# A change to a kernel

A Trainium2 kernel in raw Bass. Each change is traced through the code before it is run; then its result is given, and at the end why.

## The inputs

From the reference program:

~~~python
kernel_name = 'mk_xattn_ffn_d4_seqx_r4_8c924f'
~~~

The reference program's inputs, by name, type and shape:

~~~text
x: float32 [2, 1024, 256]
ctx_1024: float32 [2, 77, 256]
mask_BxS2_bf0: bool [2, 77]
mask_Bx1xSxS2_fk0: float32 [2, 1, 1024, 77]
L0_xattn_Wq: float32 [256, 256]
L0_xattn_bq: float32 [256]
L0_xattn_Wk: float32 [256, 256]
L0_xattn_bk: float32 [256]
L0_xattn_Wv: float32 [256, 256]
L0_xattn_bv: float32 [256]
L0_xattn_Wo: float32 [256, 256]
L0_xattn_bo: float32 [256]
L0_ffn_kernel: bfloat16 [256, 256]
L0_ffn_input_scale: float32 [1]
L0_ffn_kernel_scale: float32 [1]
L0_ffn_bias: bfloat16 [256]
L1_xattn_Wq: float32 [1024, 256]
L1_xattn_Wk: float32 [1024, 256]
L1_xattn_Wv: float32 [1024, 256]
L1_xattn_Wu: float32 [256, 1024]
L1_xattn_bu: float32 [256]
L1_xattn_qn_w: float32 [64]
L1_xattn_qn_b: float32 [64]
L1_xattn_kn_w: float32 [64]
L1_xattn_kn_b: float32 [64]
L1_ffn_router_w: float32 [8, 256]
L1_ffn_w1: float32 [8, 1024, 256]
L1_ffn_w2: float32 [8, 256, 1024]
L2_xattn_w1: float32 [256, 1024]
L2_xattn_b1: float32 [1024]
L2_xattn_w2: float32 [1024, 256]
L2_xattn_b2: float32 [256]
L2_xattn_g1: float32 [256]
L2_xattn_beta1: float32 [256]
L2_xattn_g2: float32 [256]
L2_xattn_beta2: float32 [256]
L2_xattn_g3: float32 [256]
L2_xattn_beta3: float32 [256]
L2_ffn_wg: float32 [256, 8]
L2_ffn_w1: float32 [8, 256, 512]
L2_ffn_w3: float32 [8, 256, 512]
L2_ffn_w2: float32 [8, 512, 256]
L3_xattn_Wq: float32 [256, 256]
L3_xattn_bq: float32 [256]
L3_xattn_Wk: float32 [256, 256]
L3_xattn_bk: float32 [256]
L3_xattn_Wv: float32 [256, 256]
L3_xattn_bv: float32 [256]
L3_xattn_Wo: float32 [256, 256]
L3_xattn_bo: float32 [256]
L3_ffn_clip_x: float32 [1]
L3_ffn_clip_down: float32 [1]
L3_ffn_w_gate: float32 [704, 256]
L3_ffn_w_up: float32 [704, 256]
L3_ffn_w_down: float32 [256, 704]
~~~

## The kernel

This version passes the check below. Parts that the changes do not touch are left out, as marked.

~~~python
from contextlib import ExitStack
import concourse.bass as bass
from concourse import mybir
F32 = mybir.dt.float32
F32R = mybir.dt.float32r
BF16 = mybir.dt.bfloat16
I32 = mybir.dt.int32
U8 = mybir.dt.uint8
ALU = mybir.AluOpType
ACT = mybir.ActivationFunctionType
AX = mybir.AxisListType
RMAX = bass.bass_isa.ReduceOp.max
P = 128
# ... lines 14 to 16 left out
NT = T // P
B = 2
G = 4
GT = G * P
NG = NT // G
KEYS = 77
H = 16
# ... lines 24 to 26 left out
BANK = 512
HB = BANK // KEYS
EPS = 1e-5
E = 8
class Shared:
    pass
WIDE = 64
WC = WIDE * H // P
CK = B * KEYS
PAIR = 2 * P
QUARTER = P // 4
NP = T // PAIR
class WideWeights:
    DVE_STEPS = 13
    def __init__(self, nc, ctx, i):
        def sb(name, shape, dt=F32):
            return ctx.enter_context(nc.sbuf_tensor("ww_" + name, shape, dt))
# ... lines 44 to 67 left out
    def centre(self, dve, step):
# ... lines 69 to 73 left out
        part = weights[step % 4 // 2][:, step % 2, :] if step < 4 else weights[(step - 1) % 4 // 2][:, (step - 1) % 2, :]
# ... lines 75 to 90 left out
class WideKeys:
# ... lines 92 to 95 left out
    CUT = (0, 14, 20, 26, 31, 36)
    def __init__(self, nc, k, w):
        self.nc, self.k, self.w = nc, k, w
    def allocate(self, ctx):
        def sb(name, shape, dt=F32):
            return ctx.enter_context(self.nc.sbuf_tensor("wk_" + name, shape, dt))
        self.kbd, self.kb, self.vw = sb("kbd", [P, B, HK]), sb("kb", [P, B, HK]), sb("vw", [P, B, FC, D])
    def begin(self, ctx, sem):
        def sb(name, shape, dt=F32):
            return ctx.enter_context(self.nc.sbuf_tensor("wk_" + name, shape, dt))
# ... lines 106 to 111 left out
        self.ps = ctx.enter_context(self.nc.psum_tensor("wk_ps", [P, 2, BANK], F32))
# ... lines 113 to 196 left out
    def scaled_keys(self, act):
# ... lines 198 to 200 left out
        for b in range(B):
            for half in range(2):
                rows = slice(half * WIDE, (half + 1) * WIDE)
                nc.scalar.activation(self.kbd[rows, b, :].rearrange("p (c j n) -> p c j n", c=WC, j=2)[:, :, half, :],
                                     self.kt[rows, :, b * KEYS:(b + 1) * KEYS], ACT.Identity, bias=cols[rows, 1:2],
                                     scale=cols[rows, 0:1]).then_inc(self.key_ready, 1)
# ... lines 207 to 227 left out
    def scale(self, dve, j):
# ... lines 229 to 234 left out
def wide_attention(nc, k, w, keys):
    scale, width = WIDE ** -0.5, 2 * KEYS
    with ExitStack() as ctx:
        def sb(name, shape, dt=F32):
            return ctx.enter_context(nc.sbuf_tensor("L1_" + name, shape, dt))
# ... lines 240 to 248 left out
        wide_select, quarter, part = sb("wide_select", [P, WC, QUARTER]), sb("quarter", [P, H]), sb("part", [P, PAIR])
# ... lines 250 to 252 left out
        ps = ctx.enter_context(nc.psum_tensor("L1_ps", [P, 8, BANK], F32))
# ... lines 254 to 268 left out
        for n in range(NT):
            pair, half = (n + 5) // 2, (n + 5) % 2
            if n % 2 == 1 and (n + 3) // 2 < NP:
                ring += [("part", (n + 3) // 2)]
# ... lines 273 to 278 left out
        place = {job: r for r, job in enumerate(ring)}
# ... lines 280 to 290 left out
        def _(pe):
            def turn_rows(t):
                r = place["row", t]
# ... lines 294 to 299 left out
            def queries(g, j):
                r = place["q", g, j]
# ... lines 302 to 304 left out
                for half in range(2):
                    cs = slice((2 * j + half) * P, (2 * j + half + 1) * P)
# ... lines 307 to 312 left out
            def squares_summed(g):
                r = place["part", g]
                pe.wait_ge(ring_taken, place["q", g, QJ - 1] + 1)
                pe.wait_ge(wide_select_ready, 2)
                ring_free(pe, r)
                for c in range(WC):
                    rows = slice(c % 4 * QUARTER, (c % 4 + 1) * QUARTER)
# ... lines 320 to 322 left out
            def variance(g):
                r = place["var", g]
                pe.wait_ge(ring_taken, place["part", g] + 1)
                pe.wait_ge(quarter_ready, 1)
                ring_free(pe, r)
                for u in range(2):
                    ins = nc.tensor.matmul(ring_bank(r)[:, u * H:(u + 1) * H], part[:, u * P:(u + 1) * P], quarter[:],
                                           start=True, stop=True)
                ins.then_inc(ring_psum, 1)
            def scores(n):
                b, g, us = n // BT, n // 2, slice(n % 2 * P, (n % 2 + 1) * P)
                if n:
                    pe.wait_ge(s_taken, 2 * n)
                if n % 2 == 0:
                    pe.wait_ge(ring_taken, place["q", g, QJ - 1] + 1)
# ... lines 338 to 341 left out
            def turn_probs(n, lo, hi):
                flat = s[:, n % 3].rearrange("p h n -> p (h n)")
                for f in range(lo, hi):
# ... lines 345 to 399 left out
        def _(act):
            def rows_turned(t):
                r = place["row", t]
# ... lines 403 to 408 left out
            def part_taken(g):
                r = place["part", g]
                act.wait_ge(ring_psum, r + 1)
                if g:
                    act.wait_ge(ring_psum, place["var", g - 1] + 1)
                nc.scalar.copy(part[:], ring_bank(r)[:, 0:PAIR]).then_inc(ring_taken, 1)
            def variance_taken(g):
                r = place["var", g]
# ... lines 417 to 420 left out
            def queries_taken(g, j):
                r = place["q", g, j]
                act.wait_ge(ring_psum, r + 1)
                src = ring_bank(r).rearrange("p (c n) -> p c n", c=2)
                nc.scalar.activation(qT[:, g % 2, 2 * j:2 * j + 2, :], src, ACT.Copy, scale=w.cols[:, 2:3])
# ... lines 426 to 499 left out
        def _(dve):
            chain = Chain(dve, dve_chain, 0, pad[:])
            def normalise(t):
                if t >= G:
                    dve.wait_ge(ring_psum, place["row", t - G] + 1)
                nc.vector.tensor_scalar(h[:, t % G, :], k.x[:, t, :], mv[:, t, 0:1], rstd[:, t:t + 1],
                                        ALU.subtract, ALU.mult).then_inc(h_ready, 1)
            def rows_rest(t):
                dve.wait_ge(ring_taken, place["row", t] + 1)
                if t >= 4:
                    dve.wait_ge(ring_psum, place["q", t // 2 - 2, QJ - 1] + 1)
                cs = slice(t % 2 * P, (t % 2 + 1) * P)
                nc.vector.tensor_tensor(hT_lo[:, t // 2 % 2, :, cs], hT[:, t % 2],
                                        hT_hi[:, t // 2 % 2, :, cs].bitcast(F32), ALU.subtract).then_inc(hT_lo_ready, 1)
            def query_scales(g):
                dve.wait_ge(ring_taken, place["var", g] + 1)
# ... lines 516 to 522 left out
            def take(n):
# ... lines 524 to 527 left out
                for lo, hi in ((0, 2), (2, 3)):
                    hs = slice(lo * HB, min(hi * HB, H))
                    m = min(HB, hs.stop - hs.start)
                    by = qrstd[:, n // 2 % 2, n % 2 * H + hs.start:n % 2 * H + hs.stop].rearrange("p (b h) -> p b h", b=hi - lo)
                    nc.vector.tensor_tensor(s[:, n % 3, hs, :].rearrange("p (b h) n -> p b h n", b=hi - lo),
                                            ps[:, lo:hi, 0:m * KEYS].rearrange("p b (h n) -> p b h n", h=m),
                                            spread(by, 3, [P, hi - lo, m, KEYS]), ALU.mult).then_inc(s_taken, 1)
# ... lines 535 to 593 left out
class Attention:
    def __init__(self, tag, wq, wk, wv, wo, bo, bq, bk, bv, mask, mask_is_bool, beside=None, constants=()):
# ... lines 596 to 598 left out
        self.scale, self.constants = 16 ** -0.5, constants
# ... lines 600 to 611 left out
def spread(ap, axis, shape):
    return ap.unsqueeze(axis).broadcast_to(shape)
# ... lines 614 to 637 left out
        chain(nc.vector.scalar_tensor_tensor(out=t, in0=t, scalar=-0.5, in1=v, op0=ALU.mult, op1=ALU.mult))
        chain.wait()
        chain(nc.vector.scalar_tensor_tensor(out=r, in0=t, scalar=1.5, in1=r, op0=ALU.add, op1=ALU.mult))
class Norm:
    STEPS = G + 3 + RSQRT_STEPS
    def __init__(self, nc, ctx, tag):
        def sb(name, shape):
            return ctx.enter_context(nc.sbuf_tensor(tag + name, shape, F32))
# ... lines 646 to 681 left out
def fp8_product(nc, k, i, keys):
    with ExitStack() as ctx:
        def sb(name, shape, dt=F32):
            return ctx.enter_context(nc.sbuf_tensor("f8_" + name, shape, dt))
# ... lines 686 to 704 left out
        ps_t = ctx.enter_context(nc.psum_tensor("f8_ps_t", [P, 2, KC, GT], BF16))
# ... lines 706 to 720 left out
        def _(dve):
# ... lines 722 to 760 left out
            for j in range(3):
                keys.scale(dve, j)
# ... lines 763 to 784 left out
        def _(act):
            def scaled(g):
# ... lines 787 to 789 left out
                nc.scalar.activation(hf[:, g % 2], hb[:, g % 2].rearrange("p u d -> p (u d)"), ACT.Copy,
                                     scale=inverse[:, 0:1]).then_inc(hf_ready, 1)
            def turned(g):
# ... lines 793 to 795 left out
                nc.scalar.copy(hqT[:, g % 2], ps_t[:, g % 2]).then_inc(hqT_ready, 1)
            def outputs(g):
                for half in range(2):
# ... lines 799 to 801 left out
                    nc.scalar.activation(y[:, g % 2, 2 * half:2 * half + 2, :], ps_y[:, half, :, 0:D], ACT.Copy,
                                         scale=product[:, 0:1]).then_inc(y_ready, 1)
# ... lines 804 to 810 left out
            for r in range(6, keys.CUT[1]):
                keys.take(act, r)
            for g in range(NG):
# ... lines 814 to 819 left out
                for r in range(keys.CUT[g + 1], keys.CUT[g + 2]):
# ... lines 821 to 831 left out
        def _(pe):
            for r in range(keys.CUT[1]):
                keys.multiply(pe, r)
            pe.wait_ge(weights_ready, 1)
            for g in range(NG):
# ... lines 837 to 839 left out
                for u in range(G):
                    for kc in range(KC):
                        ins = nc.tensor.transpose(ps_t[:, g % 2, kc, u * P:(u + 1) * P],
# ... lines 843 to 854 left out
                for r in range(keys.CUT[g + 1], keys.CUT[g + 2]):
                    keys.multiply(pe, r)
def route(nc, k, tag, hT, router, probs):
    with ExitStack() as ctx:
        def sb(name, shape, dt=F32):
            return ctx.enter_context(nc.sbuf_tensor(tag + name, shape, dt))
# ... lines 861 to 866 left out
        ps_t = ctx.enter_context(nc.psum_tensor(tag + "ps_rt", [P, KC, GT], F32))
# ... lines 868 to 902 left out
        def _(act):
            with act.Fori(0, NG) as g:
                act.wait_ge(hT_psum, g + 1)
                nc.scalar.copy(hg[:], ps_t[:]).then_inc(hg_ready, 1)
                if split:
                    nc.scalar.copy(hT[0][:, :, bass.ts(g, GT)], ps_t[:]).then_inc(hi_ready, 1)
                else:
                    nc.scalar.copy(hT[:, :, bass.ts(g, GT)], ps_t[:]).then_inc(hT_ready, 1)
# ... lines 911 to 913 left out
        def _(pe):
            pe.wait_ge(loaded, 16)
            for g in range(NG):
                if g:
                    pe.wait_ge(hT_ready, g)
                for u in range(G):
                    pe.wait_ge(h_ready, g * G + u + 1)
                    for kc in range(KC):
                        ins = nc.tensor.transpose(ps_t[:, kc, u * P:(u + 1) * P],
# ... lines 923 to 935 left out
TILES = 2 * T // TILE + E - 1
SLOTS = 2 * TILES
HEAD_FILL = 12
LOADS = 2
def top2_experts(nc, k, i):
    with ExitStack() as ctx:
        def sb(name, shape, dt=F32):
            return ctx.enter_context(nc.sbuf_tensor("t2_" + name, shape, dt))
        sem = Semaphores(nc, ctx, "t2_")
        rows = nc.dram_tensor("t2_rows", (ROWS, D), F32, kind="Internal").ap()
        total = nc.dram_tensor("t2_total", (ROWS, D), F32, kind="Internal").ap()
        ps = ctx.enter_context(nc.psum_tensor("t2_ps", [P, 8, BANK], F32))
# ... lines 948 to 956 left out
        gathered = [sem(f"gathered{n}") for n in range(3)]
# ... lines 958 to 969 left out
        def gather_rows(j):
            for u in range(2):
# ... lines 972 to 974 left out
                ).then_inc(gathered[j % 3], 16)
# ... lines 976 to 986 left out
        def ps_t(j):
            return ps[:, 4 + j % 2, :].rearrange("p (c n) -> p c n", c=KC)
# ... lines 989 to 999 left out
        def _(sp):
# ... lines 1001 to 1004 left out
            for m in range(BT // DUO):
                for b in range(B):
                    ts = slice(b * BT + m * DUO, b * BT + (m + 1) * DUO)
# ... lines 1008 to 1031 left out
        def _(pe):
            def turn(j):
                pe.wait_ge(gathered[j % 3], 32 * (j // 3 + 1))
                if j >= 2:
                    pe.wait_ge(hT_lo_ready, j - 1)
                for u in range(2):
                    for kc in range(KC):
                        ins = nc.tensor.transpose(ps_t(j)[:, kc, u * P:(u + 1) * P], hg[:, j % 3, u, kc * P:(kc + 1) * P],
                                                  k.ident[:])
                ins.then_inc(hT_psum, 1)
            def layer1(j):
# ... lines 1043 to 1046 left out
                for q in range(H2):
                    if j:
                        pe.wait_ge(whole_ready, (j - 1) * H2 + q + 1)
                    for half in range(2):
                        cs = slice((2 * q + half) * P, (2 * q + half + 1) * P)
# ... lines 1052 to 1056 left out
            def layer2(j):
# ... lines 1058 to 1063 left out
                for u in range(2):
                    us = slice(u * P, (u + 1) * P)
# ... lines 1066 to 1079 left out
        def _(act):
            def rows_hi(j):
# ... lines 1082 to 1084 left out
                nc.scalar.copy(hT_hi[:, j % 2], ps_t(j)).then_inc(hT_hi_ready, 1)
# ... lines 1086 to 1110 left out
        def _(dve):
            def rows_lo(j):
                dve.wait_ge(hT_hi_ready, j + 1)
                nc.vector.tensor_tensor(hT_lo[:, j % 2], ps_t(j), hT_hi[:, j % 2].bitcast(F32), ALU.subtract
# ... lines 1115 to 1146 left out
def keep_busy(nc, out, filler, count):
    for _ in range(count):
        nc.tensor.matmul(out, filler[:, 0:P], filler[:], start=True, stop=True)
def dispatch_to_tiles(nc, k, i, ctx, sem, ps, rows, total, experts, index, slot_gate, experts_ready, index_ready,
                      rows_stored, load_weights, gather_rows):
    def sb(name, shape, dt=F32):
        return ctx.enter_context(nc.sbuf_tensor("t2d_" + name, shape, dt))
    PAIRS = 2 * NT
# ... lines 1155 to 1163 left out
    before8, before, ones = sb("before8", [P, E, E]), sb("before", [P, P]), sb("ones", [P, P], BF16)
# ... lines 1165 to 1168 left out
    lanes, places, tiles_i = sb("lanes", [P, P]), sb("places", [P, SLOTS]), sb("tiles_i", [P, TILES])
# ... lines 1170 to 1177 left out
    hi, lo = sb("hi", [P, PAIRS]), sb("lo", [P, PAIRS])
    lane = sb("lane", [P, PAIRS, P])
    value = sb("value", [P, PAIRS, 2, SLOTS])
    found, filler = sb("found", [P, SLOTS]), sb("filler", [P, BANK], BF16)
# ... lines 1182 to 1187 left out
    PARTS = 4
    with nc.Block() as block:
# ... lines 1190 to 1208 left out
        def _(pool):
            nc.gpsimd.memset(filler[:], 1.0).then_inc(filler_ready, 1)
            nc.gpsimd.memset(empty[:], 0.0).then_inc(cleared, 1)
            nc.gpsimd.iota(lanes[:], [[1, P]], base=0, channel_multiplier=0, allow_small_or_imprecise_dtypes=True
# ... lines 1213 to 1244 left out
        def _(pe):
# ... lines 1246 to 1256 left out
            keep_busy(nc, ps[:, 7, :], filler, HEAD_FILL)
# ... lines 1258 to 1282 left out
            keep_busy(nc, ps[:, 7, :], filler, 28)
# ... lines 1284 to 1289 left out
            keep_busy(nc, ps[:, 7, :], filler, 44)
            for q in range(PARTS):
                pe.wait_ge(lane_ready, q + 1)
                pe.wait_ge(value_ready, q + 1)
                for m in range(q * PAIRS // PARTS, (q + 1) * PAIRS // PARTS):
                    ins = nc.tensor.matmul(ps_i, lane[:, m, :], value[:, m].rearrange("p v s -> p (v s)"),
# ... lines 1296 to 1298 left out
        def _(dve):
# ... lines 1300 to 1323 left out
            def best(values, mine):
# ... lines 1325 to 1327 left out
                chain(nc.vector.tensor_tensor(equal[:], values[:], spread(mx[:], 2, wide), ALU.is_equal))
# ... lines 1329 to 1333 left out
                chain(nc.vector.tensor_tensor(mine[:], spread(mx[:], 2, wide), order, ALU.is_equal))
# ... lines 1335 to 1377 left out
            chain(nc.vector.tensor_tensor(own[:], spread(slot[:], 1, four), spread(pair[:], 3, four), ALU.is_equal))
# ... lines 1379 to 1383 left out
            chain(nc.vector.tensor_copy(hi[:], hi_i[:]))
# ... lines 1385 to 1387 left out
            part = PAIRS // PARTS
            vs = [P, part, SLOTS]
            for q in range(PARTS):
                ms, ts = slice(q * part, (q + 1) * part), slice(q * part % NT, q * part % NT + part)
                chain(nc.vector.tensor_tensor(value[:, ms, 1, :], spread(places[:], 1, vs), spread(hi[:, ms], 2, vs),
                                              ALU.is_equal))
                nc.vector.tensor_tensor(lane[:, ms, :], spread(lanes[:], 1, [P, part, P]), spread(lo[:, ms], 2, [P, part, P]),
                                        ALU.is_equal).then_inc(lane_ready, 1)
# ... lines 1396 to 1402 left out
            chain(nc.vector.scalar_tensor_tensor(out=found[:], in0=ps_i[:, 0:SLOTS], scalar=0.0, in1=spare[:],
                                                 op0=ALU.is_equal, op1=ALU.mult))
# ... lines 1405 to 1419 left out
def transformer_block(nc, k, i):
    scale = float(D) ** -0.5
    with ExitStack() as ctx:
        def sb(name, shape, dt=F32):
            return ctx.enter_context(nc.sbuf_tensor("tb_" + name, shape, dt))
# ... lines 1425 to 1428 left out
        ctx_rows, after = sb("ctx_rows", [KEYS, B, D]), sb("after", [P, P])
# ... lines 1430 to 1443 left out
        ps = ctx.enter_context(nc.psum_tensor("tb_ps", [P, 8, BANK], F32))
# ... lines 1445 to 1504 left out
        def _(pe):
# ... lines 1506 to 1528 left out
            def scores(a):
                b, t0 = unit(a)
                pe.wait_ge(y0T_ready, a + 1)
                for u in range(DUO):
# ... lines 1533 to 1536 left out
                    for lo in range(0, keys, BANK):
                        hi = min(keys, lo + BANK)
                        for kc in range(KC):
                            ins = nc.tensor.matmul(score_row(u)[:, lo:hi], y0T[:, b, kc, t * P:(t + 1) * P],
                                                   y0T[:, b, kc, lo:hi], start=(kc == 0), stop=(kc == KC - 1))
# ... lines 1542 to 1604 left out
            filler = k.ident[:].bitcast(BF16)
            keep_busy(nc, ps[:, 7, 0:2 * P], filler, 28)
            turn_first(0)
            keep_busy(nc, ps[:, 7, 0:2 * P], filler, 6)
# ... lines 1609 to 1634 left out
        def _(act):
            def normalised(m, n, q, source, out, slot):
                act.wait_ge(moments_ready[m], n)
                for u in range(DUO):
                    nc.scalar.activation(out(u), source(u), ACT.Identity, bias=shift[:, m, n % 2, slot + u:slot + u + 1],
                                         scale=rstd[:, m, n % 2, slot + u:slot + u + 1]).then_inc(rows_ready[m], 1)
# ... lines 1641 to 1662 left out
            def turned_rows(name, q, out, ready, m):
                act.wait_ge(turned_loaded, 4 * KC * 16)
                act.wait_ge(turn_psum, turn_at[name, q] + 1)
                for kc in range(KC):
                    nc.scalar.activation(out[:, kc, :], in_halves(turn_bank(name, q))[:, kc, :], ACT.Identity,
                                         bias=turned[:, m + 1, kc:kc + 1], scale=turned[:, m, kc:kc + 1]).then_inc(ready, 1)
                act.wait_ge(ready, KC * (q + 1))
                act.sem_inc(turn_taken, 1)
            def exponentials(a):
                t0 = unit(a)[1]
                for u in range(DUO):
                    keys = (t0 + u + 1) * P
                    act.wait_ge(s_max, DUO * a + u + 1)
                    nc.scalar.activation(p[:, u, 0:keys], score_row(u)[:, 0:keys], ACT.Exp, bias=nmx[:, u:u + 1], scale=scale,
                                         accum_out=den[:, a % 2, u:u + 1]).then_inc(s_exp, 1)
            def turned_probs(a, u):
# ... lines 1679 to 1681 left out
                for m in range(turns(a, u)):
                    lo, hi = 4 * m, min(4 * m + 4, t + 1)
                    act.wait_ge(turn_psum, turn_at["p", a, u, m] + 1)
                    nc.scalar.copy(pT[:, u, lo:hi, :].rearrange("p j n -> p (j n)"),
                                   turn_bank("p", a, u, m)[:, 0:(hi - lo) * P]).then_inc(turn_taken, 1)
# ... lines 1687 to 1689 left out
            def context_exponentials(c):
                act.wait_ge(c_max, c + 1)
                for u in range(DUO):
                    nc.scalar.activation(pc[:, u, :], cs[:, u, :], ACT.Exp, bias=cnmx[:, u:u + 1], scale=scale,
# ... lines 1694 to 1777 left out
        def _(dve):
# ... lines 1779 to 1802 left out
            def maxima(a):
                t0 = unit(a)[1]
                dve.wait_ge(after_loaded, 16)
                for u in range(DUO):
# ... lines 1807 to 1814 left out
                    nc.vector.tensor_scalar(nmx[:, u:u + 1], mx[:, u:u + 1], -scale, None, ALU.mult).then_inc(s_max, 1)
            def context_maxima(c):
# ... lines 1817 to 1819 left out
                nc.vector.tensor_scalar(cnmx[:], cmx[:], -scale, None, ALU.mult).then_inc(c_max, 1)
# ... lines 1821 to 1882 left out
CAPACITY = 1024
CHID = 512
CHC = CHID // P
BIT_PAIRS = 15
VALUES = 3
CSLOTS = CAPACITY // P
# ... lines 1889 to 1895 stand in the diff
        self.s0, self.s1, self.s2 = (sb(n, [P, NT * E], BF16) for n in ("s0", "s1", "s2"))
        self.eighth, self.tile_no, self.lane_no = sb("eighth", [P, CSLOTS]), sb("tile_no", [P, NT]), sb("lane_no", [P, 1])
        self.here_ready, self.scores_ready, self.lanes_ready = sem("here_ready"), sem("scores_ready"), sem("mark_lanes")
    def iotas(self, done):
        nc = self.nc
        nc.gpsimd.iota(self.eighth[:], [[1, CSLOTS]], base=0, channel_multiplier=0, allow_small_or_imprecise_dtypes=True
                       ).then_inc(done, 1)
        nc.gpsimd.iota(self.tile_no[:], [[1, NT]], base=0, channel_multiplier=0, allow_small_or_imprecise_dtypes=True
# ... lines 1904 to 1932 stand in the diff
        return ctx.enter_context(nc.sbuf_tensor("ct_" + name, shape, dt))
    TE = NT * E
    h = sb("h", [P, NT, D])
    hT = sb("hT", [P, 2, KC, GT])
# ... lines 1937 to 1942 left out
    ones, before = sb("ones", [P, P]), sb("before", [P, P])
# ... lines 1944 to 1952 left out
    beyond, rest, filler = sb("beyond", [P, TE]), sb("rest", [P, TE]), sb("filler", [P, BANK], BF16)
    hi, s0, s1, s2 = marks_of.hi, marks_of.s0, marks_of.s1, marks_of.s2
# ... lines 1955 to 1960 left out
    with nc.Block() as block:
# ... lines 1962 to 1973 left out
        def _(pool):
            nc.gpsimd.memset(filler[:], 1.0).then_inc(filler_ready, 1)
            nc.gpsimd.iota(apart[:], [[E - 1, P]], base=0, channel_multiplier=1, allow_small_or_imprecise_dtypes=True
                           ).then_inc(iota_ready, 1)
            marks_of.iotas(iota_ready)
# ... lines 1979 to 1996 left out
        def _(pe):
# ... lines 1998 to 2008 left out
            keep_busy(nc, ps[:, 7, :], filler, HEAD_FILL)
# ... lines 2010 to 2037 left out
            for step in range(BIT_PAIRS):
                keep_busy(nc, ps[:, 7, :], filler, 5)
# ... lines 2040 to 2043 left out
            def earlier(out, marks, done):
                nc.tensor.matmul(out, before_b[:], marks[:], start=True, stop=False)
                for d in range(1, NT):
                    ins = nc.tensor.matmul(out[:, d * E:TE], ones_b[:], marks[:, 0:TE - d * E],
# ... lines 2048 to 2055 left out
        def _(dve):
# ... lines 2057 to 2068 left out
            chain(nc.vector.tensor_scalar(own[:], apart[:], 0, None, ALU.is_equal))
# ... lines 2070 to 2109 left out
            chain(nc.vector.tensor_tensor(same[:].rearrange("p (t e) -> p t e", e=E), probs[:], limit, ALU.is_equal))
            chain(nc.vector.tensor_tensor(same_b[:].rearrange("p (t e) -> p t e", e=E), probs[:], limit, ALU.is_equal))
# ... lines 2112 to 2141 left out
            chain(nc.vector.tensor_copy(hi[:].rearrange("p t e -> p (t e)"), hi_i[:]))
# ... lines 2143 to 2147 left out
def choice_experts(nc, k, i, down):
    with ExitStack() as ctx:
        def sb(name, shape, dt=F32):
            return ctx.enter_context(nc.sbuf_tensor("ch_" + name, shape, dt))
        sem = Semaphores(nc, ctx, "ch_")
        rows = nc.dram_tensor("ch_rows", (T, D), F32, kind="Internal").ap()
        total = nc.dram_tensor("ch_total", (T, D), F32, kind="Internal").ap()
        k.choice_total = total
        ps = ctx.enter_context(nc.psum_tensor("ch_ps", [P, 8, BANK], F32))
        lo = sb("lo", [P, E, NT])
        place = sb("place", [P, NT, E, MARKS, CSLOTS], BF16)
        index, score = sb("index", [P, E, CSLOTS], I32), sb("score", [P, E, CSLOTS])
        lanes = sb("lanes", [P, P])
# ... lines 2161 to 2163 left out
        marks_of = ChoiceMarks(nc, sb, sem, place)
# ... lines 2165 to 2170 left out
        with ExitStack() as early:
            choose_tokens(nc, k, i, early, sem, ps, rows, total, lo, place, index, score, value_ready, choice_stored,
                          marks_of, lambda sp: load_weights(sp, 0))
        w_hi, w_lo = [[[sb(f"w{m}_{part}{n}", w_in[m].shape, F32R) for m in range(3)] for n in range(2)]
                      for part in ("hi", "lo")]
        lane = sb("lane", [P, 2, NT, P], BF16)
        marks, number = sb("marks", [P, MARKS, CSLOTS]), sb("number", [P, CSLOTS])
        hg = sb("hg", [P, 3, G, D])
        hT_hi, hT_lo = sb("hT_hi", [P, 2, KC, GT], F32R), sb("hT_lo", [P, 2, KC, GT], F32R)
        silu, hid = sb("silu", [P, 2, GT]), sb("hid", [P, 2, GT])
        hid_hi, hid_lo = sb("hid_hi", [P, 2, CHC, GT], F32R), sb("hid_lo", [P, 2, CHC, GT], F32R)
        y = sb("y", [P, 2, G, D])
# ... lines 2183 to 2188 stand in the diff
            return ps[:, 6 + s % 2, :].rearrange("p (u d) -> p u d", u=2)
        GROUPS = E * TURNS
        w_hi_ready = [sem(f"w_hi_ready{m}") for m in range(3)]
        w_lo_ready = [sem(f"w_lo_ready{m}") for m in range(3)]
        lanes_ready, lane_ready, slots_psum, index_ready = sem("lanes"), sem("lane_ready"), sem("slots"), sem("index_ready")
        gathered = [sem(f"gathered{n}") for n in range(3)]
        added = [sem(f"added{n}") for n in range(2)]
        routed_ready, hT_psum, hT_hi_ready, hT_lo_ready = sem("routed"), sem("hT_psum"), sem("hT_hi"), sem("hT_lo")
        gu_psum, silu_ready, hid_ready = sem("gu_psum"), sem("silu_ready"), sem("hid_ready")
        hid_hi_ready, hid_lo_ready = sem("hid_hi_ready"), sem("hid_lo_ready")
        y_psum, y_ready = sem("y_psum"), sem("y_ready")
        chain_sem = sem("chain")
# ... lines 2201 to 2206 stand in the diff
                    down.load(sp)
            for n in range(2):
                sp.wait_ge(added[n], 16 * G * (GROUPS // 2))
        @block.gpsimd
        def _(pool):
            def at(s, u):
                return bass.IndirectOffsetOnAxis(ap=index[:, s // TURNS, s % TURNS * G + u:s % TURNS * G + u + 1], axis=0)
            def gather(s):
                pool.wait_ge(index_ready, s // TURNS + 1)
                if s >= 3:
                    pool.wait_ge(hT_psum, s - 2)
                for u in range(G):
                    nc.gpsimd.indirect_dma_start(out=hg[:, s % 3, u, :], out_offset=None, in_=rows, in_offset=at(s, u)
                                                 ).then_inc(gathered[s % 3], 16)
            def add(s):
                for half in range(2):
                    pool.wait_ge(y_ready, 2 * s + half + 1)
                    if s and s % TURNS == 0 and not half:
# ... lines 2225 to 2229 left out
            nc.gpsimd.iota(lanes[:], [[1, P]], base=0, channel_multiplier=0, allow_small_or_imprecise_dtypes=True
                           ).then_inc(lanes_ready, 1)
# ... lines 2232 to 2239 left out
                    add(s - 1)
            add(GROUPS - 1)
        @block.tensor
        def _(pe):
# ... lines 2244 to 2253 stand in the diff
                pe.wait_ge(routed_ready, s + 1)
                pe.wait_ge(index_ready, min((s + TURNS - 1) // TURNS + 1, E))
                if s:
                    pe.wait_ge(hT_lo_ready, s)
                for u in range(G):
                    for kc in range(KC):
                        ins = nc.tensor.transpose(ps_t(kc)[:, u * P:(u + 1) * P], hg[:, s % 3, u, kc * P:(kc + 1) * P],
                                                  k.ident[:])
                ins.then_inc(hT_psum, 1)
            def layer1(s):
                e, n = s // TURNS, s // TURNS % 2
# ... lines 2265 to 2267 left out
                for c in range(CHC):
# ... lines 2269 to 2271 left out
                    cs = slice(c * P, (c + 1) * P)
# ... lines 2273 to 2278 left out
            def layer2(s):
                e, n = s // TURNS, s // TURNS % 2
                pe.wait_ge(w_lo_ready[2], e + 1)
                pe.wait_ge(hid_lo_ready, (s + 1) * CHC)
                for half in range(2):
                    if s:
                        pe.wait_ge(y_ready, 2 * (s - 1) + half + 1)
                    for u in range(2):
                        us = slice((2 * half + u) * P, (2 * half + u + 1) * P)
                        for c in range(CHC):
                            ins = split_matmul(nc, ps_y(half)[:, u, :], (hid_hi[:, s % 2, c, us], hid_lo[:, s % 2, c, us]),
                                               (w_hi[n][2][:, c, :], w_lo[n][2][:, c, :]),
                                               start=(c == 0), stop=(c == CHC - 1))
                    ins.then_inc(y_psum, 1)
            filler = k.ident[:].bitcast(BF16)
# ... lines 2294 to 2303 stand in the diff
                layer1(s)
                if s + 1 < GROUPS:
                    turn(s + 1)
                if s:
# ... lines 2308 to 2310 left out
        def _(act):
            def weight_hi(e, m):
                act.wait_ge(w_loaded[m], 16 * (e + 1))
                if e >= 2:
                    if m < 2:
                        act.wait_ge(gu_psum, (e - 1) * TURNS * CHC)
                    else:
                        act.wait_ge(y_psum, 2 * (e - 1) * TURNS)
# ... lines 2319 to 2327 left out
                    act.wait_ge(y_psum, 2 * (q // CHC - 1))
                nc.scalar.copy(hid_hi[:, q // CHC % 2, q % CHC, :], hid[:, q % 2, :]).then_inc(hid_hi_ready, 1)
            act.wait_ge(value_ready, 1)
            marks_of.lanes(act, 0)
            for m in range(3):
                weight_hi(0, m)
            marks_of.lanes(act, 1)
            rows_hi(0)
            for s in range(GROUPS):
                for c in range(CHC):
                    q = s * CHC + c
                    act.wait_ge(gu_psum, q + 1)
                    if q >= 2:
                        act.wait_ge(hid_ready, q - 1)
                    nc.scalar.activation(silu[:, q % 2, :], ps_gu(q)[0], ACT.Silu).then_inc(silu_ready, 1)
                    if c:
                        hid_round(q - 1)
                hid_round(s * CHC + CHC - 1)
# ... lines 2346 to 2351 stand in the diff
                if 6 <= s < 13:
                    down.round(act, 2 * (s - 6))
                    down.round(act, 2 * (s - 6) + 1)
        @block.vector
        def _(dve):
            chain = Chain(dve, chain_sem)
            def one_hot(e):
                if e >= 2:
                    dve.wait_ge(slots_psum, e - 1)
                nc.vector.tensor_tensor(lane[:, e % 2], spread(lanes[:], 1, [P, NT, P]), spread(lo[:, e, :], 2, [P, NT, P]),
# ... lines 2362 to 2368 stand in the diff
                                                     op0=ALU.mult, op1=ALU.add))
                chain.wait()
                chain(nc.vector.tensor_tensor(score[:, e, :], score[:, e, :], marks[:, 2, :], ALU.add))
                chain(nc.vector.tensor_scalar(index[:, e, :], number[:], float(T - 1), None, ALU.min))
                chain.wait()
                dve.sem_inc(index_ready, 1)
            def routed(s):
                dve.wait_ge(gathered[s % 3], 16 * G * (s // 3 + 1))
                own = hg[:, s % 3]
                nc.vector.tensor_tensor(own, own, spread(score[:, s // TURNS, s % TURNS * G:(s % TURNS + 1) * G], 2,
# ... lines 2379 to 2394 left out
                if s >= 2:
                    dve.wait_ge(added[s % 2], 16 * G * (s // 2))
                nc.vector.tensor_copy(y[:, s % 2, 2 * half:2 * half + 2, :], ps_y(half)).then_inc(y_ready, 1)
            dve.wait_ge(value_ready, 1)
# ... lines 2399 to 2417 stand in the diff
                    q = s * CHC + c
                    dve.wait_ge(silu_ready, q + 1)
                    if q >= 2:
                        dve.wait_ge(hid_lo_ready, q - 1)
# ... lines 2422 to 2430 left out
                if e < E:
                    for m in ((0, 1) if s % TURNS == 0 else (2,)):
# ... lines 2433 to 2442 left out
IC = -(-IH // P)
# ... lines 2444 to 2448 left out
class DownWeights:
# ... lines 2450 to 2452 left out
    def allocate(self, ctx):
        nc = self.nc
        def sb(name, shape, dt=F32):
            return ctx.enter_context(nc.sbuf_tensor("qw_" + name, shape, dt))
# ... lines 2457 to 2462 left out
        self.chain_sem, self.ready = sem("chain"), sem("ready")
    def begin(self, ctx):
        def sb(name, shape, dt=F32):
            return ctx.enter_context(self.nc.sbuf_tensor("qw_" + name, shape, dt))
# ... lines 2467 to 2489 left out
    def scales(self, dve, scale, inv, after):
        nc = self.nc
        dve.wait_ge(self.chain_sem, after)
        nc.vector.tensor_scalar(scale, scale, 1.0 / QMAX, None, ALU.mult).then_inc(self.chain_sem, 1)
        dve.wait_ge(self.chain_sem, after + 1)
        nc.vector.reciprocal(inv, scale).then_inc(self.w_inv_ready, 1)
# ... lines 2496 to 2520 left out
    def round(self, act, n):
        nc = self.nc
        act.wait_ge(self.w_inv_ready, 1 if n < 2 * IC else 2)
        if n < 2 * IC:
            part = self.w[:, n // IC, n % IC, :]
            nc.scalar.activation(part, part, ACT.Copy, scale=self.w_inv[:, n // IC, n % IC:n % IC + 1], bias=ROUNDER
                                 ).then_inc(self.w_rounded, 1)
        else:
            kc = n - 2 * IC
            nc.scalar.activation(self.wd[:, kc, :], self.wd[:, kc, :], ACT.Copy, scale=self.d_inv[:, kc:kc + 1], bias=ROUNDER
# ... lines 2531 to 2535 left out
def int8_feed_forward(nc, k, i, out, down):
    with ExitStack() as ctx:
        def sb(name, shape, dt=F32):
            return ctx.enter_context(nc.sbuf_tensor("q8_" + name, shape, dt))
# ... lines 2540 to 2552 left out
        ps = ctx.enter_context(nc.psum_tensor("q8_ps", [P, 4, BANK], F32))
# ... lines 2554 to 2563 left out
        chain_sem, scale_ready = sem("chain"), sem("scale_ready")
# ... lines 2565 to 2592 left out
        def _(sp):
# ... lines 2594 to 2596 left out
            for n in range(2 * NG):
                ts = slice(2 * n, 2 * n + 2)
# ... lines 2599 to 2612 left out
        def _(pe):
# ... lines 2614 to 2623 left out
            def layer1(g, c):
                q, gs = g * IC + c, slice(g * GT, (g + 1) * GT)
# ... lines 2626 to 2641 left out
            keep_busy(nc, ps[:, 3, 0:2 * P], k.ident[:].bitcast(BF16), 34)
# ... lines 2643 to 2667 left out
        def _(act):
# ... lines 2669 to 2672 left out
            def round_rows(g):
                gs = slice(g * G, (g + 1) * G)
                nc.scalar.activation(h[:, gs, :], h[:, gs, :], ACT.Copy, scale=x_inverse[:, 0:1], bias=ROUNDER
                                     ).then_inc(x_rounded, 1)
            def round_hidden(g, c):
                v = hh[:, c, g * GT:(g + 1) * GT]
                nc.scalar.activation(v, v, ACT.Copy, scale=x_inverse[:, 1:2], bias=ROUNDER).then_inc(rounded, 1)
# ... lines 2680 to 2682 left out
            for t in range(HALF_T, NT):
                nc.scalar.activation(h[:, t, :], k.x[:, t, :], ACT.Identity, bias=shift[:, t:t + 1], scale=rstd[:, t:t + 1]
# ... lines 2685 to 2695 left out
            for g in range(NG):
                for c in range(IC):
# ... lines 2698 to 2701 left out
                    nc.scalar.activation(silu[:, q % 2, :], ps_g(q), ACT.Silu, scale=w_scale[:, 0, c:c + 1]
# ... lines 2703 to 2711 left out
            for g in range(NG):
                for c in range(IC):
                    if g + 1 < NG:
                        round_hidden(g + 1, c)
                    if c < HALF_C:
# ... lines 2717 to 2719 left out
                        nc.scalar.activation(hq[:, g % 2, c, :], hh[:, c, g * GT:(g + 1) * GT], ACT.Copy, bias=-ROUNDER
                                             ).then_inc(hq_act, 1)
        @block.vector
        def _(dve):
            chain = Chain(dve, chain_sem, 0, pad[:])
            def clip_rows(g):
                gs = slice(g * G, (g + 1) * G)
# ... lines 2727 to 2807 left out
def row_moments(nc, chain, tiles, st, mv, var, rstd, tmp):
    for t in tiles:
        ins = nc.vector.bn_aggr(mv[:, t, :], st[:, t, :])
    chain(ins)
    chain.wait()
    ts = slice(tiles[0], tiles[-1] + 1)
# ... lines 2814 to 2817 left out
def narrow_attention(nc, k, a, source):
    hd = 16
    with ExitStack() as ctx:
        def sb(name, shape, dt=F32):
            return ctx.enter_context(nc.sbuf_tensor(a.tag + name, shape, dt))
# ... lines 2823 to 2845 left out
        ps = ctx.enter_context(nc.psum_tensor(a.tag + "ps", [P, 8, BANK], F32))
# ... lines 2847 to 2882 left out
        def _(sp):
            def rows(g):
                ts = slice(g * G, (g + 1) * G)
# ... lines 2886 to 2918 left out
        def _(pe):
# ... lines 2920 to 2961 left out
            def scores(n):
# ... lines 2963 to 2966 left out
                for c in range(HC16):
                    for j in range(BANDS):
                        ds = slice(j * P // BANDS, (j + 1) * P // BANDS)
# ... lines 2970 to 2973 left out
            def turn_probs(n, lo, hi):
                flat = s[:, n % G].rearrange("p h n -> p (h n)")
                for f in range(lo, hi):
# ... lines 2977 to 3115 left out
        def _(dve):
# ... lines 3117 to 3125 left out
            def values_taken(half):
                dve.wait_ge(vb_psum, half + 1)
                fs = slice(half * HALF, min((half + 1) * HALF, FC - 1))
# ... lines 3129 to 3144 left out
            if first:
# ... lines 3146 to 3148 left out
                nc.vector.tensor_scalar(k.own_key[:], k.own_key[:], a.scale, None, ALU.mult).then_inc(own_key_ready, 1)
# ... lines 3150 to 3152 left out
            for c in range(HC16):
                for part in range(2):
                    nc.vector.tensor_scalar(kbd[:, c, :, part, :],
                                            ps[:, 0, c * BK:(c + 1) * BK].rearrange("p (b n) -> p b n", b=B),
                                            cols[:, 0, c:c + 1], k.own_key[:, part:part + 1], ALU.add, ALU.mult
# ... lines 3158 to 3231 left out
def program(nc, i, out):
    k = Shared()
    with ExitStack() as ctx:
        def sb(name, shape, dt=F32):
            return ctx.enter_context(nc.sbuf_tensor(name, shape, dt))
# ... lines 3237 to 3327 left out
~~~

## The check

Each version is built for the chip and then run in the instruction-level simulator with its race detector on. The run must end, and the outputs must be finite and agree with the reference within bounds. A version can fail by a data race, a semaphore race, a deadlock, NaN or inf, wrong values, a read of memory that it has not written, or a refusal by the build. The simulator fills memory that was never written with NaN and refuses most reads of bytes that still belong to an earlier tile. The race detector takes semaphore waits and drains, with what follows from them, as order. Queue order serves between TensorE's matmuls and transposes, except in the row-tile case below; on another engine it does not order a compute instruction's write after an earlier compute instruction's read, whatever the distance. It also counts as data races, when nothing orders them, two engines on one PSUM bank and 32-partition quadrant, reads included; two matmuls from different row tiles of one tiling mode into one bank and quadrant; and two Pool instructions in which different Q7 cores both read or both write the same 16 partitions, the cores being counted from each operand's start partition. A wait on an engine's compute instruction covers its earlier compute instructions. Most reads of SBUF or PSUM bytes last written under another tensor's name are refused, padding included.

## Change 1, to the kernel above

~~~diff
--- before.py
+++ after.py
@@ -1889,7 +1889,6 @@
 MARKS = 5
 TURNS = 2
 class ChoiceMarks:
-    CUT = (0, 2, 8)
     def __init__(self, nc, sb, sem, place):
         self.nc, self.place = nc, place
         self.hi, self.here = sb("hi", [P, NT, E]), sb("here", [P, NT, E, CSLOTS])
@@ -1904,29 +1903,26 @@
                        ).then_inc(done, 1)
         nc.gpsimd.iota(self.lane_no[:], [[0, 1]], base=0, channel_multiplier=1, allow_small_or_imprecise_dtypes=True
                        ).then_inc(done, 1)
-    def fill(self, dve, part):
-        nc, es = self.nc, slice(self.CUT[part], self.CUT[part + 1])
-        n = es.stop - es.start
-        shape = [P, NT, n, CSLOTS]
-        here = self.here[:, :, es, :]
-        nc.vector.tensor_tensor(here, spread(spread(self.eighth[:], 1, [P, n, CSLOTS]), 1, shape),
-                                spread(self.hi[:, :, es], 3, shape), ALU.is_equal).then_inc(self.here_ready, 1)
-        dve.wait_ge(self.here_ready, part + 1)
+    def fill(self, dve, e):
+        nc = self.nc
+        shape = [P, NT, CSLOTS]
+        here = self.here[:, :, e, :]
+        nc.vector.tensor_tensor(here, spread(self.eighth[:], 1, shape), spread(self.hi[:, :, e], 2, shape), ALU.is_equal
+                                ).then_inc(self.here_ready, 1)
+        dve.wait_ge(self.here_ready, e + 1)
         for m, s in enumerate((self.s0, self.s1, self.s2)):
-            nc.vector.tensor_tensor(self.place[:, :, es, m, :], here,
-                                    spread(s[:].rearrange("p (t e) -> p t e", e=E)[:, :, es], 3, shape), ALU.mult
+            nc.vector.tensor_tensor(self.place[:, :, e, m, :], here,
+                                    spread(s[:].rearrange("p (t e) -> p t e", e=E)[:, :, e], 2, shape), ALU.mult
                                     ).then_inc(self.scores_ready, 1)
-        nc.vector.tensor_tensor(self.place[:, :, es, 3, :], here, spread(spread(self.tile_no[:], 2, [P, NT, n]), 3, shape),
-                                ALU.mult).then_inc(self.scores_ready, 1)
-    def lanes(self, act, part):
-        es = slice(self.CUT[part], self.CUT[part + 1])
-        act.wait_ge(self.here_ready, part + 1)
-        self.nc.scalar.activation(self.place[:, :, es, 4, :], self.here[:, :, es, :], ACT.Copy, scale=self.lane_no[:, 0:1]
+        nc.vector.tensor_tensor(self.place[:, :, e, 3, :], here, spread(self.tile_no[:], 2, shape), ALU.mult
+                                ).then_inc(self.scores_ready, 1)
+    def lanes(self, act, e):
+        act.wait_ge(self.here_ready, e + 1)
+        self.nc.scalar.activation(self.place[:, :, e, 4, :], self.here[:, :, e, :], ACT.Copy, scale=self.lane_no[:, 0:1]
                                   ).then_inc(self.lanes_ready, 1)
     def ready(self, pe, e):
-        part = 0 if e < self.CUT[1] else 1
-        pe.wait_ge(self.scores_ready, 4 * (part + 1))
-        pe.wait_ge(self.lanes_ready, part + 1)
+        pe.wait_ge(self.scores_ready, 4 * (e + 1))
+        pe.wait_ge(self.lanes_ready, e + 1)
 def choose_tokens(nc, k, i, ctx, sem, ps, rows, total, lo, place, index, score, value_ready, choice_stored, marks_of,
                   first_loads):
     def sb(name, shape, dt=F32):
@@ -2183,6 +2179,8 @@
         down.begin(ctx)
         def ps_t(kc):
             return ps[:, kc, :]
+        def ps_marks(e):
+            return ps[:, 6 if e == 1 else 0, 0:MARKS * CSLOTS]
         def ps_gu(q):
             return ps[:, 2 + 2 * (q % 2), :], ps[:, 3 + 2 * (q % 2), :]
         def ps_y(s):
@@ -2201,6 +2199,7 @@
         block = ctx.enter_context(nc.Block())
         @block.sync
         def _(sp):
+            sp.wait_ge(gathered[0], 16 * G)
             for e in range(1, E):
                 load_weights(sp, e)
                 if e == 1:
@@ -2244,10 +2243,10 @@
             def slots(e):
                 pe.wait_ge(lane_ready, e + 1)
                 marks_of.ready(pe, e)
-                if e:
+                if e >= 2:
                     pe.wait_ge(hT_lo_ready, TURNS * (e - 1) + 1)
                 for t in range(NT):
-                    ins = nc.tensor.matmul(ps_t(0)[:, 0:MARKS * CSLOTS], lane[:, e % 2, t, :],
+                    ins = nc.tensor.matmul(ps_marks(e), lane[:, e % 2, t, :],
                                            place[:, t, e].rearrange("p v s -> p (v s)"), start=(t == 0), stop=(t == NT - 1))
                 ins.then_inc(slots_psum, 1)
             def turn(s):
@@ -2294,10 +2293,11 @@
             keep_busy(nc, ps[:, 7, 0:2 * P], filler, 24)
             pe.wait_ge(value_ready, 1)
             slots(0)
-            keep_busy(nc, ps[:, 7, 0:2 * P], filler, 72)
+            keep_busy(nc, ps[:, 7, 0:2 * P], filler, 36)
+            slots(1)
+            keep_busy(nc, ps[:, 7, 0:2 * P], filler, 8)
             turn(0)
-            keep_busy(nc, ps[:, 7, 0:2 * P], filler, 14)
-            slots(1)
+            keep_busy(nc, ps[:, 7, 0:2 * P], filler, 12)
             for s in range(GROUPS):
                 if s % TURNS == 0 and 1 < s // TURNS + 1 < E and s:
                     slots(s // TURNS + 1)
@@ -2346,6 +2346,8 @@
                 if s + 1 < GROUPS:
                     rows_hi(s + 1)
                 e = s // TURNS + 1
+                if s % TURNS == 1 and e + 1 < E:
+                    marks_of.lanes(act, e + 1)
                 if e < E:
                     for m in ((0, 1) if s % TURNS == 0 else (2,)):
                         weight_hi(e, m)
@@ -2362,7 +2364,7 @@
                                         ALU.is_equal).then_inc(lane_ready, 1)
             def table(e):
                 dve.wait_ge(slots_psum, e + 1)
-                chain(nc.vector.tensor_copy(marks[:].rearrange("p v s -> p (v s)"), ps_t(0)[:, 0:MARKS * CSLOTS]))
+                chain(nc.vector.tensor_copy(marks[:].rearrange("p v s -> p (v s)"), ps_marks(e)))
                 chain.wait()
                 chain(nc.vector.tensor_tensor(score[:, e, :], marks[:, 0, :], marks[:, 1, :], ALU.add))
                 chain(nc.vector.scalar_tensor_tensor(out=number[:], in0=marks[:, 3, :], scalar=float(P), in1=marks[:, 4, :],
@@ -2399,19 +2401,21 @@
             marks_of.fill(dve, 0)
             dve.wait_ge(lanes_ready, 1)
             one_hot(0)
-            one_hot(1)
             table(0)
-            marks_of.fill(dve, 1)
             for m in range(3):
                 weight_lo(0, m)
+            marks_of.fill(dve, 1)
+            one_hot(1)
+            table(1)
             routed(0)
             rows_lo(0)
-            table(1)
             routed(1)
             for s in range(GROUPS):
                 e = s // TURNS + 1
                 if s % TURNS == 0 and e + 1 < E:
                     one_hot(e + 1)
+                if s % TURNS == 1 and e + 1 < E:
+                    marks_of.fill(dve, e + 1)
                 if s % TURNS == 0 and 1 < e < E:
                     table(e)
                 for c in range(CHC):
~~~

### Trace

**Step 1. The hunks in order.**
- `CUT` leaves `ChoiceMarks`.
- `fill` and `lanes` take an expert `e` rather than a part, and `ready` no longer derives a part from its `e`. They touch `here`, `place`, `here_ready`, `scores_ready` (4 per expert) and `lanes_ready` (1 per expert).
- `ps_marks(e)` is new: bank 6 for expert 1, bank 0 otherwise, 40 columns.
- SP first waits on `gathered[0]` for `16 * G`.
- `slots(e)` drops its `hT_lo_ready` wait for e=1 and writes `ps_marks(e)`.
- On PE, `slots(1)` moves ahead of `turn(0)`, and the filler counts change.
- ACT gains `lanes(act, e + 1)` on odd `s`.
- `table` reads `ps_marks(e)`.
- On DVE, `fill(1)`, `one_hot(1)`, `table(1)` now precede `routed(0)`, and `fill(e + 1)` runs on odd `s`.

**Step 2. Shapes in `fill`.** `here[:, :, e, :]` is [P, NT, 8]. `eighth` [P, 8] spread at axis 1 gives [P, NT, 8]. `hi[:, :, e]` is [P, NT], and spread at axis 2 gives [P, NT, 8]. The rearranged `s[:, :, e]` and `tile_no` are [P, NT], also spread at axis 2. The output `place[:, :, e, m, :]` is [P, NT, 8]. Every operand is in SBUF, starts at partition 0 and has one fewer dimension than before. The ACT copy in `lanes` has matching [P, NT, 8] sides and a [P, 1] scale. All are legal.

**Step 3. Is every expert filled, once and in order?** DVE calls `fill(0)` and `fill(1)` before the loop. In the loop, s=1 has e=1 and gives `fill(2)`; s=3 gives `fill(3)`; s=11 has e=6 and gives `fill(7)`; s=13 would give 8 and is excluded. ACT calls `lanes` 0 and 1 before its loop, then 2 at s=1 through 7 at s=11. The counts match: `here_ready` reaches e+1 at the e-th fill, `scores_ready` reaches 4(e+1), `lanes_ready` reaches e+1. Each semaphore is incremented by one engine only, in sequence, so a threshold names one increment.

**Step 4. Data order inside `fill`.** The multiplies read `here` after `dve.wait_ge(self.here_ready, e + 1)`. ACT reads it after the same threshold. DVE writes marks 0 to 3 and ACT writes mark 4, which are disjoint 16-byte pieces. No expert's region is rewritten, so no write follows a read there. PE reads `place[:, t, e]` only after both waits in `ready`.

**Step 5. Are the late fills reading live storage?** `fill(7)` at s=11 reads `hi`, `s0` to `s2`, `eighth` and `tile_no`. `ChoiceMarks(nc, sb, sem, place)` receives the `sb` of `choice_experts`, entered outside `with ExitStack() as early`. Those tensors outlive the early scope, and the tensors allocated later cannot take their bytes. `lo` is allocated the same way.

**Step 6. Deadlock at the start.** DVE: `fill(0)`, `one_hot(0)`, `table(0)` needs `slots_psum` 1. PE `slots(0)` needs `lane_ready` 1, scores 4 and mark lanes 1; ACT supplies the last first of all. Next DVE runs `weight_lo(0, m)`, fed by ACT's `weight_hi(0, m)`, which stand before `lanes(act, 1)`. The weights of expert 0 come from the `load_weights(sp, 0)` callback in `choose_tokens`. Then `fill(1)` releases ACT's `lanes(1)`, `one_hot(1)` makes `lane_ready` 2, and PE `slots(1)` has scores 8 and lanes 2, so `table(1)` proceeds. `routed(0)` needs `gather(0)`, which needs only `index_ready` 1. `turn(0)` then has `routed_ready` 1. Had PE kept `turn(0)` before `slots(1)`, there would be a cycle, but the move matches the DVE order.

**Step 7. SP's new wait.** Could it hold back something that `gather(0)` needs? That gather depends on `table(0)`, which depends on no weight of expert 1 or later. Could `gather(3)` also meet the threshold of `16 * G`? It waits on `hT_psum` 1, hence on `turn(0)`, `routed(0)` and its `gathered[0]` wait for the full count. The four DMAs of `gather(0)` alone therefore meet SP's threshold, even if SP observes it late.

**Step 8. Bank 6.** `slots(1)` writes it after the block of `choose_tokens` has ended; the fillers here write bank 7. DVE's `table(1)` reads bank 6 after `slots_psum` 2. The next writer is `layer2(0)` at `ps_y(0)`, with `pe.wait_ge(self...)` absent for s=0. What orders it? `pe.wait_ge(hid_lo_ready, (s + 1) * CHC)`: DVE's `hid_lo` work follows `table(1)`. Even earlier, `turn(0)` waits on `routed_ready` 1, incremented after `table(1)`. The write cannot overtake the read.

**Step 9. Bank 0.** `slots(0)` writes, `table(0)` reads, `turn(0)` overwrites. Its `routed_ready` wait covers `table(0)`. `slots(2)` at s=2 waits on `hT_lo_ready` 3, after rows of turn 2 were read by ACT and DVE. `turn(3)` writes bank 0 next and waits on `index_ready` min(4//2+1, 8) = 3, so `table(2)` is finished. For `slots(3)`, the wait is 5 and `turn(5)` needs index 4. The last, `slots(7)` at s=12, waits for 13, and `turn(13)` needs 8. The two-turn spacing holds.

**Step 10. Reuse of `marks`, `number` and `lane`.** `table(1)` overwrites `marks` after `table(0)` read it, and queue order would not suffice. `table` ends with `chain.wait()` after the last `marks[:, 2, :]` and `number` readers, which closes it. `one_hot(1)` takes the unused half of `lane`; `one_hot(2)` at s=0 waits on `slots_psum` 1, `one_hot(3)` at s=2 on 2.

**Step 11. Deadlock in a middle trip.** At s=1 ACT runs `rows_hi(2)` then `lanes(2)`, needing `here_ready` 3. DVE issues `fill(2)` at the head of s=1, after trip 0, which needs only ACT's trip 0 work among the printed lines. PE's `slots(2)` is first in trip 2, so it does not block `turn(2)` or `layer1(1)`, which trip 1 needs. The s=11 trip for expert 7 has the same form. The DVE placement of `rows_lo` and outputs inside the loop is left out, but it is not changed.

**Step 12. Weighing.** No fault is found. The riskiest new access is `slots(1)` and `table(1)` in bank 6, which `layer2(0)` reuses; the `routed_ready` and `hid_lo_ready` waits close it. SP's wait on a semaphore that later gathers raise is the second concern, closed by `gather(3)` waiting on `hT_psum`. The forecast is that the version passes.

Verdict before the run: it passes the check (chance of passing: 88 in 100).

### Result

The version passed the check. It also gave the right result on a Trainium2 chip.

## Why change 1 passed

A near version failed with a data race:

~~~text
RaceCondition: Single-core race (core 0)
READ(ch_here) without proper synchronization with prior op WRITE(ch_here) which is DVE instruction #1798, but this READ is only synchronized with DVE instructions through #1791.
Prior Instruction I-16281 : DVE TensorTensor out=[dt.float32@ch_here_set+16:[[1024, 128], [64, 16], [1, 8]]] in=[dt.float32@ch_eighth_set:[[8, 128], [0, 16], [1, 8]], dt.float32@ch_hi_set+2:[[128, 128], [8, 16], [0, 8]]] op=AluOpType.is_equal  update:S[ch_here_ready]++1
[cut]
~~~

From that version to this one:

~~~diff
--- before.py
+++ after.py
@@ -2334,5 +2334,4 @@
             marks_of.lanes(act, 1)
             rows_hi(0)
-            marks_of.lanes(act, 2)
             for s in range(GROUPS):
                 for c in range(CHC):
@@ -2411,5 +2410,4 @@
             routed(0)
             rows_lo(0)
-            marks_of.fill(dve, 2)
             routed(1)
             for s in range(GROUPS):
~~~

The easiest place to break is the count in `fill`. `dve.wait_ge(self.here_ready, e + 1)` guards the multiplies that read `here`, and it is right only if `fill(e)` is the (e+1)-th call. Here the calls are `fill(0)` and `fill(1)`, then `marks_of.fill(dve, e + 1)` at s = 1, 3, ..., 11 for experts 2 to 7. Each threshold therefore names its own write.

The near version also called `marks_of.fill(dve, 2)` before the loop and kept the call at s = 1. The first brings `here_ready` to 3. The second raises it to 4 but waits for 3, already met, so its reads are not ordered after its write. The message fits: `ch_here_set+16` with `ch_hi_set+2` is expert 2 at 8 slots each, and the prior write is a DVE `is_equal`. It does not name the reader: likely a multiply of the repeated `fill`. The extra `marks_of.lanes(act, 2)` likewise leaves ACT's second pass waiting for 3.

The rule is the message's, a read synchronized only through #1791 while the write is #1798. The Trainium skill's page on VectorE also says that AWS's compiler treats a same-engine read after write as needing a semaphore. By the code, `fill(3)` would then wait for 4 with its own increment being the fifth; not run.

The trace in hindsight. The forecast was right. Step 3 decided it, by counting each expert filled once with `here_ready` at e+1, and step 4 tied the reads to that count. Step 8 misquotes one wait: "`pe.wait_ge(self...)` absent for s=0". The line absent for s=0 is `pe.wait_ge(y_ready, 2 * (s - 1) + half + 1)`; the order it derives stands. The other counts recompute: thresholds 3, 5 and 13 for `slots(2)`, `slots(3)` and `slots(7)`, and index needs 3, 4 and 8. The increments of `routed_ready` and `hid_lo_ready` in steps 6, 8 and 9 rest on left-out lines; the pass shows no race there in the simulator.

To carry over. When a producer waits for a threshold computed from its index on a counter that each call raises by one, list every call, before and inside the loop, and check that the call for e is number e+1. A repeated call makes its own wait already true and shifts every later one.
